# A change to a kernel

A Trainium2 kernel in Tile for eight cores. Each change is traced through the code before it is run; then its result is given, and at the end why.

## The inputs

From the reference program:

~~~python
kernel_name = 'mk_seq_postln_d1_jaxref_r4_3ed2c7'
~~~

The reference program's inputs, by name, type and shape, before any split over the cores:

~~~text
L0_attn_x: bfloat16 [8, 1024, 512]
L0_attn_Wq: bfloat16 [512, 512]
L0_attn_bq: bfloat16 [512]
L0_attn_Wk: bfloat16 [512, 512]
L0_attn_bk: bfloat16 [512]
L0_attn_Wv: bfloat16 [512, 512]
L0_attn_bv: bfloat16 [512]
L0_attn_Wo: bfloat16 [512, 512]
L0_attn_bo: bfloat16 [512]
L0_ffn_gate_w: bfloat16 [1408, 512]
L0_ffn_up_w: bfloat16 [1408, 512]
L0_ffn_down_w: bfloat16 [512, 1408]
L0_ffn_gate_s: bfloat16 [1408]
L0_ffn_up_s: bfloat16 [1408]
L0_ffn_down_s: bfloat16 [512]
~~~

## The kernel

This version passes the check below.

~~~python
import ml_dtypes
import numpy as np
from concourse import bass, mybir
BF = mybir.dt.bfloat16
F32 = mybir.dt.float32
ACT = mybir.ActivationFunctionType
OP = mybir.AluOpType
AX = mybir.AxisListType
P = 128
NEG = -1.0e30
def input_shard_spec():
    cores = ("core_a", "core_b", "hbm")
    return {
        "L0_attn_x": (cores, None, None),
        "L0_attn_Wv": (cores, None),
        "L0_attn_Wo": (cores, None),
        "L0_ffn_gate_w": (cores, None),
        "L0_ffn_up_w": (cores, None),
        "L0_ffn_down_w": (cores, None),
        "L0_ffn_gate_s": (cores,),
        "L0_ffn_up_s": (cores,),
        "L0_ffn_down_s": (cores,),
    }
def _consts():
    ident = np.eye(P, dtype=np.float32)
    mask_l = np.zeros((P, P), np.float32)
    mask_r = np.zeros((P, 512), np.float32)
    tok = (np.arange(P) // 16) % 2
    key = (np.arange(512) // 16) % 2
    for r in range(2):
        mask_l[r] = tok == r
        mask_r[r] = np.where(key != r, NEG, 0.0)
    bf = ml_dtypes.bfloat16
    return np.concatenate([ident, -ident], axis=1).astype(bf), np.concatenate([mask_l, mask_r], axis=1).astype(bf)
class _InOrder:
    def __init__(self, tc, eng):
        self._tc, self._eng = tc, eng
    def __getattr__(self, name):
        f = getattr(self._eng, name)
        def issue(*args, **kwargs):
            return self._tc.keep_in_program_order(f(*args, **kwargs))
        return issue
def kernel(tc, ins, outs):
    nc = tc.nc
    from contextlib import ExitStack
    x = ins["L0_attn_x"][0]
    out = outs[0]
    groups = [list(range(8))]
    NT = 8
    with ExitStack() as ctx:
        keep = ctx.enter_context(tc.sbuf_pool(name="keep", bufs=1))
        psa = ctx.enter_context(tc.psum_pool(name="psa", bufs=2))
        pss = ctx.enter_context(tc.psum_pool(name="pss", bufs=2))
        psf = ctx.enter_context(tc.psum_pool(name="psf", bufs=4))
        mid = ctx.enter_context(tc.sbuf_pool(name="mid", bufs=4))
        early_ctx = ExitStack()
        early = early_ctx.enter_context(tc.sbuf_pool(name="early", bufs=1))
        ident_np, mask_np = _consts()
        ident_t = keep.tile([P, 2 * P], BF, name="ident_t")
        nc.sync.dma_start(ident_t[:], nc.inline_tensor(ident_np, name="ident_c")[:])
        ident = ident_t[:, 0:128]
        neg_ident = ident_t[:, 128:256]
        pe_, dve, act, pool = (_InOrder(tc, e) for e in (nc.tensor, nc.vector, nc.scalar, nc.gpsimd))
        zero = early.tile([P, 512], BF, name="zero")
        dve.memset(zero[:], 0.0)
        ramp = psa.tile([P, 512], F32, name="ramp", tag="a")
        for _ in range(7):
            pe_.matmul(ramp[:], zero[:, 0:128], zero[:], start=True, stop=True)
        xn = early.tile([P, 8, 512], BF, name="xn")
        xv = x.rearrange("(j p) e -> p j e", p=P)
        wn = {k: early.tile([P, 4, 512], BF, name="n_" + k) for k in "qk"}
        def load_wn(k):
            nc.sync.dma_start(out=wn[k][:], in_=ins["L0_attn_W" + k].rearrange("(j p) e -> p j e", p=P))
        for q in range(4):
            if q == 2:
                load_wn("q")
            nc.sync.dma_start(out=xn[:, 2 * q : 2 * q + 2, :], in_=xv[:, 2 * q : 2 * q + 2, :])
        sm = early.tile([48, 4, 32], BF, name="sm")
        for k, nm in enumerate(("L0_attn_bq", "L0_attn_bk", "L0_attn_bv")):
            nc.sync.dma_start(
                out=sm[16 * k : 16 * k + 16],
                in_=ins[nm][:].rearrange("(h d) -> h d", d=32).unsqueeze(1).to_broadcast([16, 4, 32]),
            )
        load_wn("k")
        von = early.tile([P, 512], BF, name="von")
        nc.sync.dma_start(out=von[0:64], in_=ins["L0_attn_Wv"][:, :])
        nc.sync.dma_start(out=von[64:128], in_=ins["L0_attn_Wo"][:, :])
        gun = early.tile([P, 3, 512], BF, name="gun")
        gus = early.tile([P, 3], BF, name="gus")
        nc.vector.memset(gun[32:64, 2, :], 0.0)
        nc.vector.memset(gus[32:64, 2:3], 0.0)
        for q, nm in enumerate(("gate", "up")):
            w, sv = ins[f"L0_ffn_{nm}_w"], ins[f"L0_ffn_{nm}_s"][:].unsqueeze(1)
            nc.sync.dma_start(out=gun[:, q, :], in_=w[0:128, :])
            nc.sync.dma_start(out=gun[64 * q : 64 * q + 48, 2, :], in_=w[128:176, :])
            nc.sync.dma_start(out=gus[:, q : q + 1], in_=sv[0:128])
            nc.sync.dma_start(out=gus[64 * q : 64 * q + 48, 2:3], in_=sv[128:176])
        dn = early.tile([64, 1408], BF, name="dn")
        nc.sync.dma_start(out=dn[:], in_=ins["L0_ffn_down_w"][:, :])
        ds = early.tile([P, 64], BF, name="ds")
        nc.sync.dma_start(out=ds[:], in_=ins["L0_ffn_down_s"][:].unsqueeze(0).to_broadcast([P, 64]))
        mask = keep.tile([P, 640], BF, name="mask")
        nc.sync.dma_start(mask[:], nc.inline_tensor(mask_np, name="mask_c")[:])
        mask_l = mask[:, 0:128]
        mask_r = mask[:, 128:640]
        bo = early.tile([P, 512], BF, name="bo")
        nc.sync.dma_start(out=bo[:], in_=ins["L0_attn_bo"][:].unsqueeze(0).to_broadcast([P, 512]))
        xr = keep.tile([P, NT, 512], BF, name="xr")
        xrows = x.rearrange("(h i r) e -> i h r e", h=16, i=8, r=8)
        for i in range(NT):
            nc.sync.dma_start(out=xr[:, i, :], in_=xrows[i])
        halfc = keep.tile([P, 1], F32, name="halfc")
        nc.vector.memset(halfc[:], -0.5)
        qbd_f = keep.tile([P, 128, 64], F32, name="qbd_f")
        vbd_f = keep.tile([P, 128, 64], F32, name="vbd_f")
        for t in (qbd_f, vbd_f):
            for half in range(2):
                nc.gpsimd.memset(t[:, 64 * half : 64 * half + 64, :], 0.0)
        qbd = qbd_f[:].bitcast(BF)
        vbd = vbd_f[:].bitcast(BF)
        def evac(dst, src, eng):
            if eng is act:
                act.copy(dst, src)
            else:
                eng.tensor_copy(dst, src)
        vo = keep.tile([P, 8, 4, 128], BF, name="vo")
        gu = keep.tile([P, 4, 2, 1408], BF, name="gu")
        dT = keep.tile([P, 8, 11, 64], BF, name="dT")
        weights_ctx = ExitStack()
        wcc = weights_ctx.enter_context(
            tc.collective(replica_groups=groups, shared_outs=[vo[:], gu[:], dT[:]], sems=3)
        )
        def gather(n, buf, dst, src, pattern):
            inc = wcc.remote_dma_broadcast_einops(dst, src, remote_sem=wcc.sems[n], repeat=pattern)
            wcc.wait_inc(wcc.sems[n], inc, acquire=[buf])
        xT = keep.tile([P, 4, 1024], BF, name="xT")
        wT = {k: early.tile([P, 4, 512], BF, name="wT" + k) for k in "qk"}
        def x_t(q, engs):
            pt = psf.tile([P, 4, 256], BF, name="pt", tag="f")
            for c in range(4):
                for j in range(2):
                    pe_.transpose(pt[:, c, j * 128 : j * 128 + 128], xn[:, 2 * q + j, c * 128 : c * 128 + 128], ident)
            n = 4 // len(engs)
            for u, e in enumerate(engs):
                evac(xT[:, n * u : n * u + n, 256 * q : 256 * q + 256], pt[:, n * u : n * u + n], e)
        def w_t(k, c2, eng):
            pt = psf.tile([P, 2, 512], BF, name="pt", tag="f")
            for u in range(2):
                c = 2 * c2 + u
                for j in range(4):
                    pe_.transpose(pt[:, u, j * 128 : j * 128 + 128], wn[k][:, j, c * 128 : c * 128 + 128], ident)
            evac(wT[k][:, 2 * c2 : 2 * c2 + 2, :], pt[:], eng)
        x_t(0, [dve])
        x_t(1, [act])
        w_t("q", 0, dve)
        w_t("q", 1, act)
        x_t(2, [dve])
        pst = psa.tile([P, 48], BF, name="pst", tag="a")
        small = keep.tile([P, 48], F32, name="small")
        x_t(3, [dve, act])
        pe_.transpose(pst[:], sm[:].rearrange("p b d -> p (b d)"), ident[0:48, 0:48])
        dve.tensor_copy(small[:], pst[:])
        q_sb = early.tile([P, 256, 16], BF, name="q_sb")
        k_sb = keep.tile([P, 256, 16], BF, name="k_sb")
        v_sb = keep.tile([P, 256, 16], BF, name="v_sb")
        proj = dict(q=q_sb, k=k_sb, v=v_sb)
        def project(k, hps):
            n = "qkv".index(k)
            for hp in hps:
                ps = psf.tile([P, 2, 256], F32, name="psqkv", tag="f")
                for hh in range(2):
                    h = 2 * hp + hh
                    for c in range(4):
                        if k == "v":
                            w = vo[:, hp, c, 32 * hh : 32 * hh + 32]
                        else:
                            w = wT[k][:, c, 32 * h : 32 * h + 32]
                        for b in range(4):
                            pe_.matmul(
                                ps[32 * b : 32 * b + 32, hh, :],
                                w,
                                xT[:, c, b::4],
                                start=(c == 0),
                                stop=(c == 3),
                                tile_position=(0, 32 * b),
                            )
                dst = proj[k][:, :, 2 * hp : 2 * hp + 2].rearrange("p m h -> p h m")
                if hp % 2 == 0:
                    dve.tensor_tensor(
                        dst,
                        ps[:],
                        small[:, 16 * n + 2 * hp : 16 * n + 2 * hp + 2].unsqueeze(2).to_broadcast([P, 2, 256]),
                        op=OP.add,
                    )
                else:
                    for hh in range(2):
                        h = 2 * hp + hh
                        act.activation(
                            dst[:, hh, :], ps[:, hh, :], ACT.Identity, bias=small[:, 16 * n + h : 16 * n + h + 1]
                        )
        def spread_q(eng, half):
            for b in range(4):
                pr = slice(32 * b, 32 * b + 32)
                eng.tensor_copy(
                    qbd[pr, 64 * half : 64 * half + 64, 32 * b : 32 * b + 32],
                    q_sb[pr, 128 * half : 128 * half + 128, :].rearrange("p (g m) h -> p g (m h)", m=2),
                )
        def project_v(half, quad, eng):
            t0 = 512 * half
            ps = psf.tile([P, 4, 128], F32, name="psv", tag="f")
            for hh in range(4):
                h = 4 * quad + hh
                for c in range(4):
                    for b in range(4):
                        pe_.matmul(
                            ps[32 * b : 32 * b + 32, hh, :],
                            vo[:, h // 2, c, 32 * (h % 2) : 32 * (h % 2) + 32],
                            xT[:, c, t0 + b : t0 + 512 : 4],
                            start=(c == 0),
                            stop=(c == 3),
                            tile_position=(0, 32 * b),
                        )
            dst = v_sb[:, 128 * half : 128 * half + 128, 4 * quad : 4 * quad + 4].rearrange("p m h -> p h m")
            bias = small[:, 32 + 4 * quad : 36 + 4 * quad]
            nd = {"dve": 4, "act": 0, "both": 2}[eng]
            if nd:
                dve.tensor_tensor(
                    dst[:, 0:nd], ps[:, 0:nd], bias[:, 0:nd].unsqueeze(2).to_broadcast([P, nd, 128]), op=OP.add
                )
            if nd < 4:
                for hh in range(nd, 4):
                    act.activation(dst[:, hh, :], ps[:, hh, :], ACT.Identity, bias=bias[:, hh : hh + 1])
        project("q", range(0, 2))
        w_t("k", 0, act)
        w_t("k", 1, dve)
        project("q", range(2, 4))
        vo_src = early.tile([P, 4, 128], BF, name="vo_src")
        pt = psa.tile([P, 4, 128], BF, name="pt2", tag="a")
        for c in range(4):
            pe_.transpose(pt[:, c, :], von[:, c * 128 : c * 128 + 128], ident)
        act.copy(vo_src[:], pt[:])
        gather(0, vo[:], vo[:], vo_src[:], "R p e c -> S p R e c")
        gun2 = early.tile([P, 3, 512], BF, name="gun2")
        gusf = early.tile([P, 3], F32, name="gusf")
        dve.tensor_copy(gusf[:, 0:2], gus[:, 0:2])
        dve.tensor_copy(gusf[0:112, 2:3], gus[0:112, 2:3])
        for q in range(3):
            pr = P if q < 2 else 112
            dve.tensor_scalar(gun2[0:pr, q, :], gun[0:pr, q, :], gusf[0:pr, q : q + 1], None, op0=OP.mult)
        project("q", range(4, 8))
        spread_q(dve, 0)
        project("k", range(0, 2))
        gu_src = early.tile([P, 4, 2, 176], BF, name="gu_src")
        for q in range(3):
            pr = P if q < 2 else 112
            pt = psa.tile([P, 4, 128], BF, name="pt2", tag="a")
            for c in range(4):
                pe_.transpose(pt[:, c, 0:pr], gun2[0:pr, q, c * 128 : c * 128 + 128], ident[0:pr, 0:pr])
            if q < 2:
                act.copy(gu_src[:, :, q, 0:128], pt[:])
            else:
                for g in range(2):
                    act.copy(gu_src[:, :, g, 128:176], pt[:, :, 64 * g : 64 * g + 48])
        project("k", range(2, 4))
        d_src = early.tile([P, 11, 64], BF, name="d_src")
        pt = psa.tile([P, 11, 64], BF, name="pt2", tag="a")
        for c in range(11):
            pe_.transpose(pt[:, c, :], dn[:, c * 128 : c * 128 + 128], ident[0:64, 0:64])
        dve.tensor_tensor(d_src[:], pt[:], ds[:].unsqueeze(1).to_broadcast([P, 11, 64]), op=OP.mult)
        def xr_add(i):
            pool.tensor_tensor(xr[:, i, :], xr[:, i, :], bo[:], op=OP.add)
        for i in range(4):
            xr_add(i)
        gather(
            1,
            gu[:],
            gu[:].rearrange("p e g i -> p (e g) i"),
            gu_src[:].rearrange("p e g i -> p (e g) i"),
            "R p e i -> S p e (R i)",
        )
        for i in range(4, 8):
            xr_add(i)
        gather(
            2,
            dT[:],
            dT[:].rearrange("p r c h -> p r (c h)"),
            d_src[:].rearrange("p c h -> p (c h)"),
            "R p f -> S p R f",
        )
        spread_q(pool, 1)
        project("k", range(4, 8))
        scale = 1.0 / np.sqrt(32.0)
        NS = 3
        dram = ctx.enter_context(tc.tile_pool(name="dram", bufs=1, space=bass.MemoryType.DRAM))
        rows = [dram.tile([8, 65536], BF, name=f"rows{i}") for i in range(NT - NS)]
        smx, mxs, pes, sms, rcs, pns, pTs = ({} for _ in range(7))
        def s_mm(i):
            m0 = 32 * i
            pl, tag = (psf, "f") if i in (2, 3) else (pss, "s")
            s = smx[i] = pl.tile([P, 16, 32], F32, name="s", tag=tag)
            for g in range(16):
                pe_.matmul(
                    s[:, g, :],
                    qbd[:, 16 * i + g, :],
                    k_sb[:, m0 + 2 * g : m0 + 2 * g + 2, :].rearrange("p m h -> p (m h)"),
                    start=(g == 0),
                    stop=False,
                )
            pe_.matmul(s[:].rearrange("p g k -> p (g k)"), mask_l, mask_r, start=False, stop=True)
        def s_max(i):
            mxs[i] = mid.tile([P, 16], BF, name="mx")
            dve.tensor_reduce(mxs[i][:], smx[i][:], axis=AX.X, op=OP.max)
        def s_exp(i):
            s = smx[i]
            pe_.matmul(
                s[:],
                neg_ident,
                mxs[i][:].unsqueeze(2).to_broadcast([P, 16, 32]),
                start=False,
                stop=True,
                skip_group_check=True,
            )
            pes[i] = mid.tile([P, 16, 32], BF, name="pe", bufs=2)
            act.activation(pes[i][:], s[:], ACT.Exp, scale=float(scale))
        def s_sum(i):
            sms[i] = mid.tile([P, 16], F32, name="sums")
            dve.tensor_reduce(sms[i][:], pes[i][:], axis=AX.X, op=OP.add)
        def s_norm(i):
            rs = mid.tile([P, 16], F32, name="rs")
            dve.reciprocal(rs[:], sms[i][:])
            pns[i] = mid.tile([P, 16, 32], BF, name="pn", bufs=2)
            pool.tensor_tensor(pns[i][:], pes[i][:], rs[:].unsqueeze(2).to_broadcast([P, 16, 32]), op=OP.mult)
        def s_t(i):
            pTs[i] = mid.tile([P, 16, 32], BF, name="pT")
            dve.transpose(pTs[i][:].rearrange("p g k -> p (g k)"), pns[i][:].rearrange("p g k -> p (g k)"))
        vts = {}
        junk = keep.tile([P, 1], F32, name="junk")
        def v_t(i):
            vts[i] = mid.tile([P, 16, 32], BF, name="vt", bufs=2)
            dve.transpose(
                vts[i][:].rearrange("p g d -> p (g d)"),
                v_sb[:, 32 * i : 32 * i + 32, :].rearrange("p m h -> p (m h)"),
            )
        def v_spread(i, engs):
            for b, e in enumerate(engs):
                pr = slice(32 * b, 32 * b + 32)
                evac(vbd[pr, 16 * i : 16 * i + 16, 32 * b : 32 * b + 32], vts[i][pr], e)
        project_v(0, 0, "dve")
        s_mm(0)
        s_max(0)
        s_mm(1)
        s_max(1)
        project_v(0, 1, "act")
        s_exp(0)
        s_sum(0)
        s_norm(0)
        project_v(0, 2, "act")
        s_exp(1)
        project_v(0, 3, "dve")
        v_t(0)
        s_t(0)
        v_spread(0, [dve, dve, act, pool])
        s_sum(1)
        s_norm(1)
        s_mm(2)
        s_max(2)
        s_mm(3)
        s_max(3)
        project_v(1, 0, "act")
        early_ctx.close()
        late = ctx.enter_context(tc.sbuf_pool(name="late", bufs=2, reuse_waits="tile"))
        ypool = ctx.enter_context(tc.sbuf_pool(name="ypool", bufs=1, reuse_waits="tile"))
        rows += [ypool.tile([P, 8, 512], BF, name=f"srow{i}") for i in range(NS)]
        y = ypool.tile([P, NT, 512], BF, name="y")
        yT, os_, oTs, hds, zs, zps, pts, sgs, ups = ({} for _ in range(9))
        def ln_scale(mv, tagp):
            ve = late.tile([P, 3], F32, name=tagp + "ve")
            dve.tensor_scalar(ve[:, 0:1], mv[:, 1:2], 1e-5, None, op0=OP.add)
            pool.tensor_tensor(ve[:, 1:2], ve[:, 0:1], halfc[:], op=OP.pow)
            return ve
        def ln_stats(z, tagp):
            st = late.tile([P, 6], F32, name=tagp + "st")
            dve.bn_stats(st[:], z)
            mv = late.tile([P, 2], F32, name=tagp + "mv")
            dve.bn_aggr(mv[:], st[:])
            ve = ln_scale(mv, tagp)
            pool.tensor_scalar(ve[:, 2:3], mv[:, 0:1], ve[:, 1:2], -1.0, op0=OP.mult, op1=OP.mult)
            return ve
        def ln_apply(dst, z, ve):
            act.activation(dst, z, ACT.Identity, bias=ve[:, 2:3], scale=ve[:, 1:2])
        def av_mm(i):
            o = os_[i] = pss.tile([P, 16, 32], F32, name="o", tag="s")
            for g in range(16):
                pe_.matmul(o[:, g, :], vbd[:, 16 * i + g, :], pTs[i][:, g, :], start=True, stop=True)
        def av_ev(i):
            oTs[i] = late.tile([P, 4, 16, 8], BF, name="oT")
            act.copy(
                oTs[i][:].rearrange("p a h r -> p r a h"),
                os_[i][:].rearrange("p g k -> p (g k)").rearrange("p (r a h) -> p r a h", r=8, a=4),
            )
        def wo_mm(i):
            zp = zps[i] = psa.tile([P, 8, 64], F32, name="zp", tag="a")
            for a in range(4):
                pe_.matmul(
                    zp[:], oTs[i][:, a].rearrange("p h r -> p (h r)"), vo[:, :, a, 64:128], start=(a == 0), stop=(a == 3)
                )
        def z_stats(i):
            z = late.tile([P, 512], F32, name="z")
            dve.tensor_tensor(z[:], zps[i][:].rearrange("p r c -> p (r c)"), xr[:, i, :], op=OP.add)
            zs[i] = (z, ln_stats(z[:], "a"))
        def z_norm(i):
            z, ve = zs[i]
            ln_apply(y[:, i, :], z[:], ve)
        def y_t(i, eng):
            pt = psa.tile([P, 4, 128], BF, name="ypt", tag="a")
            for c in range(4):
                pe_.transpose(pt[:, c, :], y[:, i, c * 128 : c * 128 + 128], ident)
            yT[i] = late.tile([P, 4, 128], BF, name="yT")
            if eng is act:
                act.copy(yT[i][:], pt[:])
            else:
                eng.tensor_copy(yT[i][:], pt[:])
        def gate_up(i, grp):
            if grp == 0:
                hds[i] = late.tile([P, 11, 128], BF, name="hd")
            hd = hds[i]
            i0 = 4 * grp
            n = min(4, 11 - i0)
            acc = []
            for g in range(2):
                ps = psf.tile([P, 4, 128], F32, name="gup", tag="f")
                for k in range(n):
                    ic = i0 + k
                    for e in range(4):
                        pe_.matmul(
                            ps[:, k, :],
                            gu[:, e, g, ic * 128 : ic * 128 + 128],
                            yT[i][:, e, :],
                            start=(e == 0),
                            stop=(e == 3),
                        )
                acc.append(ps)
            sg = late.tile([P, 4, 128], BF, name="sg")
            act.activation(sg[:, 0:n], acc[0][:, 0:n], ACT.Silu)
            dve.tensor_tensor(hd[:, i0 : i0 + n, :], acc[1][:, 0:n], sg[:, 0:n], op=OP.mult)
        dps, z2s = {}, {}
        def down_mm(i, lo, hi):
            if lo == 0:
                dps[i] = psf.tile([P, 8, 64], F32, name="dp", tag="f")
            for ic in range(lo, hi):
                pe_.matmul(dps[i][:], hds[i][:, ic, :], dT[:, :, ic, :], start=(ic == 0), stop=(ic == 10))
        def down_stats(i):
            z2 = late.tile([P, 512], F32, name="z2")
            dve.tensor_tensor(z2[:], dps[i][:].rearrange("p r c -> p (r c)"), y[:, i, :], op=OP.add)
            z2s[i] = (z2, ln_stats(z2[:], "b"))
        def finish_tile(i):
            z2, ve = z2s[i]
            fin = late.tile([P, 512], BF, name="fin")
            ln_apply(fin[:], z2[:], ve)
            send(i, fin)
        def last_tile(i):
            z2 = late.tile([P, 512], F32, name="z2")
            st = late.tile([P, 2, 6], F32, name="lst")
            for u in range(2):
                dp = psf.tile([P, 4, 64], F32, name="dph", tag="f")
                cols = slice(256 * u, 256 * u + 256)
                for ic in range(11):
                    pe_.matmul(
                        dp[:], hds[i][:, ic, :], dT[:, 4 * u : 4 * u + 4, ic, :], start=(ic == 0), stop=(ic == 10)
                    )
                dve.tensor_tensor(z2[:, cols], dp[:].rearrange("p r c -> p (r c)"), y[:, i, cols], op=OP.add)
                dve.bn_stats(st[:, u, :], z2[:, cols])
            mv = late.tile([P, 2], F32, name="bmv")
            dve.bn_aggr(mv[:], st[:])
            ve = ln_scale(mv, "b")
            fin = late.tile([P, 512], BF, name="fin")
            dve.tensor_scalar(fin[:], z2[:], mv[:, 0:1], ve[:, 1:2], op0=OP.subtract, op1=OP.mult)
            send(i, fin)
        def send(i, fin):
            if i < NT - NS:
                dst = rows[i].rearrange("R (p e) -> R p e", p=P)
                inc = cc.remote_dma_broadcast_einops(dst, fin[:], remote_sem=cc.sems[i], repeat="R p f -> S R p f")
                cc.wait_inc(cc.sems[i], inc, acquire=[dst])
                nc.sync.dma_start(
                    out=out.rearrange("R (h i r) e -> i h R (r e)", h=16, i=8, r=8)[i],
                    in_=rows[i].rearrange("R (h k) -> h R k", h=16),
                )
            else:
                dst = rows[i][:]
                inc = cc.remote_dma_broadcast_einops(dst, fin[:], remote_sem=cc.sems[i], repeat="R p f -> S p R f")
                cc.wait_inc(cc.sems[i], inc, acquire=[dst])
                orow = out.rearrange("R (h i r) e -> i R h r e", h=16, i=8, r=8)[i]
                for R in range(8):
                    eng = (nc.sync, nc.gpsimd, nc.scalar, nc.gpsimd)[R % 4] if i == NT - 1 else nc.sync
                    eng.dma_start(out=orow[R], in_=dst[:, R, :])
        av_mm(0)
        av_ev(0)
        v_t(1)
        s_t(1)
        v_spread(1, [pool, pool, act, act])
        project_v(1, 1, "act")
        wo_mm(0)
        z_stats(0)
        s_exp(2)
        project_v(1, 2, "dve")
        av_mm(1)
        av_ev(1)
        s_sum(2)
        s_norm(2)
        s_exp(3)
        project_v(1, 3, "dve")
        z_norm(0)
        y_t(0, dve)
        wo_mm(1)
        act.activation(junk[:], halfc[:], ACT.Silu)
        z_stats(1)
        v_t(2)
        s_t(2)
        v_spread(2, [dve, dve, pool, act])
        s_sum(3)
        s_norm(3)
        weights_ctx.close()
        with tc.collective(replica_groups=groups, shared_outs=[t[:] for t in rows], sems=NT) as cc:
            for i in range(NT):
                j = 4 + i if i in (0, 2) else NT
                gate_up(i, 0)
                if i > 0:
                    finish_tile(i - 1)
                    if i + 2 < NT:
                        av_mm(i + 2)
                        av_ev(i + 2)
                if i == 0:
                    z_norm(1)
                gate_up(i, 1)
                if i == 0:
                    av_mm(2)
                    av_ev(2)
                if i + 3 < NT:
                    v_t(i + 3)
                    v_spread(i + 3, [dve] * 4)
                if i + 1 < NT:
                    y_t(i + 1, dve if i in (4, 6) else act)
                gate_up(i, 2)
                if i == 0:
                    s_t(3)
                if j < NT:
                    s_mm(j)
                    s_max(j)
                    s_mm(j + 1)
                    s_max(j + 1)
                if i + 2 < NT:
                    wo_mm(i + 2)
                    z_stats(i + 2)
                if i == NT - 1:
                    last_tile(i)
                    break
                down_mm(i, 0, 5)
                if j < NT:
                    s_exp(j)
                    s_exp(j + 1)
                    s_sum(j)
                    s_norm(j)
                    s_sum(j + 1)
                    s_norm(j + 1)
                down_mm(i, 5, 11)
                if i + 2 < NT:
                    z_norm(i + 2)
                down_stats(i)
                if j < NT:
                    s_t(j)
                    s_t(j + 1)
~~~

## The check

Each version is built for the chip and then run in the instruction-level simulator with its race detector on. The run must end, and the outputs must be finite and agree with the reference within bounds. A version can fail by a data race, a semaphore race, a deadlock, NaN or inf, wrong values, a read of memory that it has not written, or a refusal by the build. The simulator fills memory that was never written with NaN and refuses most reads of bytes that still belong to an earlier tile. Tile gives a tile its slot at its first write; tiles of one tag take their slots in the order in which the code first writes them, while other ready work may be reordered; a deadlock over slots is found when the kernel is built.

## Change 1, to the kernel above

~~~diff
--- before.py
+++ after.py
@@ -1,6 +1,7 @@
 import ml_dtypes
 import numpy as np
 from concourse import bass, mybir
+from concourse.replica_groups import get_cc_xor_peer_info
 BF = mybir.dt.bfloat16
 F32 = mybir.dt.float32
 ACT = mybir.ActivationFunctionType
@@ -32,6 +33,9 @@
         mask_r[r] = np.where(key != r, NEG, 0.0)
     bf = ml_dtypes.bfloat16
     return np.concatenate([ident, -ident], axis=1).astype(bf), np.concatenate([mask_l, mask_r], axis=1).astype(bf)
+def eight_engines(mask):
+    bits = [b for b in range(16) if mask >> b & 1]
+    return sum(1 << b for b in bits[-8:])
 class _InOrder:
     def __init__(self, tc, eng):
         self._tc, self._eng = tc, eng
@@ -486,13 +490,29 @@
                     in_=rows[i].rearrange("R (h k) -> h R k", h=16),
                 )
             else:
-                dst = rows[i][:]
-                inc = cc.remote_dma_broadcast_einops(dst, fin[:], remote_sem=cc.sems[i], repeat="R p f -> S p R f")
-                cc.wait_inc(cc.sems[i], inc, acquire=[dst])
-                orow = out.rearrange("R (h i r) e -> i R h r e", h=16, i=8, r=8)[i]
-                for R in range(8):
-                    eng = (nc.sync, nc.gpsimd, nc.scalar, nc.gpsimd)[R % 4] if i == NT - 1 else nc.sync
-                    eng.dma_start(out=orow[R], in_=dst[:, R, :])
+                gather_rows(i, fin)
+        def gather_rows(i, fin):
+            dst = rows[i][:]
+            orow = out.rearrange("R (h i r) e -> i R h r e", h=16, i=8, r=8)[i]
+            ET = mybir.EngineType
+            last = i == NT - 1
+            for arm in tc.SwitchCoreId([ET.Pool, ET.SP] + ([ET.Activation] if last else [])):
+                rank = arm.logical % 8
+                if rank > 0:
+                    root = get_cc_xor_peer_info(arm.logical, rank, node_id_4=arm.node_id_4)
+                    cc.remote_dma(
+                        dst[:, rank, :],
+                        fin[:],
+                        remote_sem=cc.sems[i],
+                        pid=root.peer_pid,
+                        routing_id=root.peer_routing_id,
+                        dma_engine_mask=eight_engines(root.peer_dma_mask),
+                    )
+                else:
+                    cc.wait_inc(cc.sems[i], 7 * 8, acquire=[dst])
+                    for R in range(8):
+                        eng = (nc.sync, nc.gpsimd, nc.scalar, nc.gpsimd)[R % 4] if last else nc.sync
+                        eng.dma_start(out=orow[R], in_=dst[:, R, :] if R else fin[:])
         av_mm(0)
         av_ev(0)
         v_t(1)
~~~

### Trace

1. The hunks, in order.
 - Import: `get_cc_xor_peer_info`; no buffer.
 - `eight_engines(mask)`: pure Python, keeps the highest eight set bits of a 16-bit mask.
 - `send`, `else` branch (i = 5, 6, 7, since NT - NS = 5): calls `gather_rows(i, fin)`.
 - `gather_rows`: touches `rows[5..7]` (`srow0..2`, [128, 8, 512] BF), `fin` (tag `fin`, two slots), `cc.sems[5..7]`, `out`, and queues Pool, SP and, for i = 7, Activation. No PSUM bank, pool tag or tile is added.

2. Names and scope. `gather_rows` is defined after `send`, inside `kernel`, and first called from `finish_tile(5)` in the loop trip i = 6. By then `cc` is bound by the `with`, and `tc`, `NT`, `rows`, `out`, `fin` are all in scope. `mybir.EngineType` is an attribute of an imported module. `eight_engines(0xFFFF)` gives bits 8 to 15, that is 0xFF00; a mask with exactly eight bits comes back unchanged. Closed for names.

3. Who sends where? Rank 1 calls `get_cc_xor_peer_info(arm.logical, 1, ...)`: 1 xor 1 = 0. Rank 5: 5 xor 5 = 0. Rank 7: 7 xor 7 = 0. Each non-root arm therefore names core 0 of its group, if the helper's second argument is the xor distance, as its name says. Its body is not printed. The destination is `dst[:, rank, :]`, [128, 512] at columns 512·rank of the root's row; the source `fin[:]` is [128, 512] BF. Seven senders fill slots 1 to 7, disjointly.

4. Who writes slot 0? Nobody on the root. Would a NaN be read? The store is `in_=dst[:, R, :] if R else fin[:]`, so R = 0 reads `fin`, which `ln_apply(fin[:], z2[:], ve)` (tiles 5, 6) or `dve.tensor_scalar(fin[:], ...)` (tile 7) wrote in full. Slots 1 to 7 are read after the wait. The conditional line closes it.

5. Shapes of the stores. `orow[R]` is [16, 8, 512] over h, r, e; the SBUF side is [128, 512]. For R = 0, `fin[:]` has the same [128, 512] shape and dtype as `dst[:, 0, :]`. Partition p = 8h + r follows from `xrows` (h, r) order, and `fin` is that rank's own tile. For the root, rank 0, R = 0 is its own batch, so the value is right.

6. Semaphore count. The wait is `7 * 8` = 56. Seven senders on eight engines each: the Trainium skill's page on DMA says that each participating engine's last descriptor is a +1 write, ordered after that engine's data. Eight engines then give 8 per sender, 56 in all, reached only when all seven have landed. Could a remote DMA instead post 16, as a local one does? Local HWDGE has its sequencer write the missing 16 − k, and SWDGE posts on all 16. How `cc.remote_dma` counts under `dma_engine_mask` is not printed; the constant and the helper agree with a count per masked engine. A peer mask with fewer than eight bits would leave the wait short and hang; the mask's contents are not printed.

7. Can different increments meet one wait? Tile 5 uses `cc.sems[5]`, tile 6 `cc.sems[6]`, tile 7 `cc.sems[7]`; `sems=NT` gives eight. Each has one wait, at the total of all its increments, so a partial sum from faster peers never reaches 56. On ranks 1 to 7 these semaphores receive nothing and nothing waits on them. Closed by the one-semaphore-per-tile indexing.

8. May a sender write before the root's `srow` is free? `srow` lies in `ypool`, opened after `early_ctx.close()`, so its bytes may have belonged to `early` tiles. A sender on core 3 must not run ahead of core 0's last read there. `shared_outs=[t[:] for t in rows]` still lists the three rows, and the send is still a method of `cc`. By then the sender has also passed earlier tiles: `wait_inc` for rows 0 to 4 covers broadcasts from all cores, the root's included. The collective's entry handshake is not printed; the listing of the rows is the line this rests on.

9. Reuse of `fin`. Two slots: tile 7 takes the slot of tile 5. On rank 3 the reader of tile 5's `fin` is the remote DMA; on the root it is the R = 0 store. Tile releases a tile after all its accessors, and both reads name `fin[:]`, so `fin` of tile 7 waits on them. Whether a remote send reports local completion is again not printed, though the tile argument is visible to the tracker.

10. Deadlock across the switch. Root, tile 5: Pool or SP sits at 56. Meanwhile cores 1 to 7 need only their own tile 5 and the ready state; after that point no later tile of theirs waits on the root's tile 5. The root's Pool may be held before the `pow` of tile 6, which delays only the root. Tile 7 adds Activation to the switch; `last_tile` ends the loop, so no later Activation work depends on it. No cycle appears.

11. Engines inside the arms. Tiles 5 and 6 use `nc.sync` for stores, and SP is listed. Tile 7 uses sync, gpsimd and scalar, and Activation is appended for exactly that tile. If the engine that issues `cc.remote_dma` or `wait_inc` were outside the list the build could refuse; SP and Pool cover the DMA issuers, and the defaults are not printed. A plain copy without transpose, cast or accumulate is legal on all three.

12. The widest semantic change: the stores. Before, every core ran eight stores for tiles 5 to 7 into its own `out`. Now ranks 1 to 7 store nothing for those tiles; only rank 0 has full rows. Does the check read `out` on ranks 1 to 7? If it does, 3/8 of those outputs are unwritten and show as NaN. `input_shard_spec` speaks of inputs only, and no printed line says from which core the output is taken. On core 0 all of `out` is written: tiles 0 to 4 through `rows[i].rearrange`, tiles 5 to 7 through the arm. The change names the receiver `root` throughout and keeps the count consistent with that, which fits an output taken from the first core, but does not prove it.

13. Weighing. Addresses, shapes, names, the local R = 0 substitution, semaphore totals and slot reuse all hold on the printed lines. Two risks remain: the unwritten tiles on ranks 1 to 7, which would surface as NaN, and the hand-made count of 56. The riskiest new access is the root's read of slots 1 to 7, closed by `cc.wait_inc(cc.sems[i], 7 * 8, acquire=[dst])`. The forecast is a pass, with the replicated output as the main doubt.

Verdict before the run: it passes the check (chance of passing: 57 in 100).

### Result

The version passed the check.

## Why change 1 passed

A near version read memory that it had not written, or went out of bounds:

~~~text
concourse.bass_interp.WorkerFailure: Worker process crashed during simulation: 2 (exit code 1), 3 (exit code 1), 4 (exit code 1), 5 (exit code 1), 6 (exit code 1), 7 (exit code 1), 8 (exit code 1)
Worker 2 raised RuntimeError: Attempt to read data for sbuf tensor srow2_1358 (id: 55) accessed memory that's potentially conflicting with
- q_sb_251 (line 167, id: 30)
(The other workers' errors are in this exception's `raised`, and on stderr.)
~~~

From that version to this one:

~~~diff
--- before.py
+++ after.py
@@ -491,7 +491,13 @@
                 )
             else:
-                dst = rows[i][:]
-                for arm in tc.SwitchCoreId([mybir.EngineType.Pool]):
-                    rank = arm.logical % 8
+                gather_rows(i, fin)
+        def gather_rows(i, fin):
+            dst = rows[i][:]
+            orow = out.rearrange("R (h i r) e -> i R h r e", h=16, i=8, r=8)[i]
+            ET = mybir.EngineType
+            last = i == NT - 1
+            for arm in tc.SwitchCoreId([ET.Pool, ET.SP] + ([ET.Activation] if last else [])):
+                rank = arm.logical % 8
+                if rank > 0:
                     root = get_cc_xor_peer_info(arm.logical, rank, node_id_4=arm.node_id_4)
                     cc.remote_dma(
@@ -503,10 +509,9 @@
                         dma_engine_mask=eight_engines(root.peer_dma_mask),
                     )
-                    if rank == 0:
-                        cc.wait_inc(cc.sems[i], 64, acquire=[dst])
-                orow = out.rearrange("R (h i r) e -> i R h r e", h=16, i=8, r=8)[i]
-                for R in range(8):
-                    eng = (nc.sync, nc.gpsimd, nc.scalar, nc.gpsimd)[R % 4] if i == NT - 1 else nc.sync
-                    eng.dma_start(out=orow[R], in_=dst[:, R, :])
+                else:
+                    cc.wait_inc(cc.sems[i], 7 * 8, acquire=[dst])
+                    for R in range(8):
+                        eng = (nc.sync, nc.gpsimd, nc.scalar, nc.gpsimd)[R % 4] if last else nc.sync
+                        eng.dma_start(out=orow[R], in_=dst[:, R, :] if R else fin[:])
         av_mm(0)
         av_ev(0)
~~~

Tiles 5 to 7 now land only on rank 0: every other rank pushes `fin[:]` to the root's `dst[:, rank, :]`. The rule, from the message and the check: the simulator refuses most reads of bytes that still belong to an earlier tile. On ranks 1 to 7 nothing writes `rows[5..7]`, so no store there may read them. The `else:` branch keeps it right: all reads of `dst` sit in rank 0's arm.

The near version put the eight `eng.dma_start(out=orow[R], in_=dst[:, R, :])` after the switch, on every core. Its message names `srow2_1358` against `q_sb_251`: a row tile from `ypool`, opened after `early_ctx.close()`, over `q_sb`'s old bytes. Workers 2 to 8 failed and worker 1 is not listed, which fits ranks 1 to 7 (the numbering is likely). In the original kernel the same reads ran on every core, protected by `remote_dma_broadcast_einops`, which filled all eight slots everywhere.

On rank 0, slot 0 is unwritten too now, and `dst[:, R, :] if R else fin[:]` avoids it. Seven senders on eight engines give 56, matching `7 * 8`; the near version counted 64 because rank 0 also sent to itself. `cc.wait_inc` holds no engine, but `acquire=[dst]` makes the reads of slots 1 to 7 wait.

On a chip. No chip run of this version is shown, and a pass in the simulator leaves that open.

The trace in hindsight. The forecast was right. Step 4, with the arm split in step 12, decided it, though step 12 worried only about unwritten outputs and never asked whether ranks 1 to 7 could read stale `srow` bytes.

Step 10 is half false: of "Pool or SP sits at 56" only the SP half holds for tile 5. The call executes nothing; the later reads of `dst` wait, and for tiles 5 and 6 those are on `nc.sync`, so "The root's Pool may be held" has no ground there.

Step 8 is false: "the sender has also passed earlier tiles". `wait_inc` for rows 0 to 4 holds accesses to those rows, not the sends.

Step 7 is false where it says that on ranks 1 to 7 "these semaphores receive nothing and nothing waits on them". The arms announce different totals, so the join pads the other arms up to 56, and the end of the kernel waits for every announced count.

The pass settles the doubts over the count of 56 and over outputs on ranks 1 to 7. Steps 6, 8 and 12 rested on what is not printed.

To carry over. When a broadcast becomes a gather to one core, check that every read of the destination moves into that core's arm, and that the root's own slot is either written or bypassed.
